# A change to a kernel

A Trainium2 kernel in Tile for eight cores. Each change is traced through the code before it is run; then its result is given, and at the end why.

## The inputs

From the reference program:

~~~python
kernel_name = 'mk_pixart_resid_d1_seqx_r8_bc4d80'
~~~

The reference program's inputs, by name, type and shape, before any split over the cores:

~~~text
x: bfloat16 [16, 128, 128]
ctx_1024: bfloat16 [16, 128, 128]
cond_1024: bfloat16 [16, 128]
L0_xcond_fusion_W: bfloat16 [128, 256]
L0_xcond_fusion_b: bfloat16 [128]
L0_xcond_ln_gamma: bfloat16 [128]
L0_xcond_ln_beta: bfloat16 [128]
L0_ffn_Wq: bfloat16 [128, 128]
L0_ffn_bq: bfloat16 [128]
L0_ffn_Wk: bfloat16 [128, 128]
L0_ffn_bk: bfloat16 [128]
L0_ffn_Wv: bfloat16 [128, 128]
L0_ffn_bv: bfloat16 [128]
L0_ffn_Wo: bfloat16 [128, 128]
L0_ffn_bo: bfloat16 [128]
L0_ffn_router_w: bfloat16 [128, 1]
L0_ffn_router_b: bfloat16 [1]
L0_ffn_W1: bfloat16 [4, 128, 512]
L0_ffn_b1: bfloat16 [4, 512]
L0_ffn_W2: bfloat16 [4, 512, 128]
L0_ffn_b2: bfloat16 [4, 128]
L0_ffn_ln1_g: bfloat16 [128]
L0_ffn_ln1_b: bfloat16 [128]
L0_ffn_ln2_g: bfloat16 [128]
L0_ffn_ln2_b: bfloat16 [128]
~~~

## The kernel

This version passes the check below.

~~~python
import numpy as np
import ml_dtypes
from concourse import mybir
ACT = mybir.ActivationFunctionType
OP = mybir.AluOpType
AX = mybir.AxisListType
BF = mybir.dt.bfloat16
F16 = mybir.dt.float16
F32 = mybir.dt.float32
I32 = mybir.dt.int32
P = 128
EPS = 1e-5
NB = 2
BIG = 1e30
_CORES = ("core_a", "core_b", "hbm")
def input_shard_spec():
    return {"x": (_CORES, None, None)}
R_COND, R_GAM, R_BET, R_FB, R_BV, R_BO, R_RW, R_G1, R_B1, R_B2 = 0, 4, 5, 6, 7, 8, 9, 10, 11, 12
NA, NBV = 6, 7
NV = NA + NBV
def _consts():
    eye = np.eye(P, dtype=np.float32)
    cen = eye - 1.0 / P
    return np.concatenate([eye, cen, -cen], 1).astype(np.float16)
def _consts2():
    t = np.zeros((P, 3 * P), np.float32)
    t[0, 0:P] = 1.0
    for c in range(2):
        t[c, P + c * P:P + (c + 1) * P] = 1.0
    return t.astype(np.float16)
def _masks():
    t = np.zeros((P, 4, P), np.float32)
    for e in range(4):
        t[e, e] = -BIG
    return t.reshape(P, 4 * P).astype(ml_dtypes.bfloat16)
def _chunksel():
    t = np.zeros((P, 4, P), np.float32)
    for c in range(4):
        t[32 + c, c] = 1.0
    return t.reshape(P, 4 * P).astype(ml_dtypes.bfloat16)
def _consts32():
    t = np.zeros((P, 8), np.float32)
    for p in range(P):
        t[p, (p % 64) // 16] = 1.0
    t[:4, 4] = [0, 1, 2, 3]
    return t
HOPS = {"PA": 197, "PD": 197, "DP": 176, "AP": 163, "AD": 152, "DA": 152, "DD": 127, "AA": 127, "AG": 61, "DG": 68,
        "GD": 70, "GA": 70, "GP": 110, "PP": 0, "GG": 60, "PG": 150}
class Sched:
    def __init__(self):
        self.free = {}
        self.events = {}
        self.units = {}
        self.fill = lambda gap: None
    def start(self, s, eng):
        return max(s[0] + (HOPS.get(s[4] + eng, 110) if s[4] else 0), self.free.get(eng, 0))
    def pick(self, s):
        y = s[1]
        if y[0] == "X":
            return min(((e, d) for e, d in y[1]), key=lambda o: self.start(s, o[0]) + o[1])
        return (y[1], y[2]) if y[0] == "F" else y
    def run(self, gens, starts, prio):
        live = []
        for i, g in enumerate(gens):
            s = [starts[i], None, g, prio[i], None]
            if self.advance(s, None):
                live.append(s)
        while live:
            moved = False
            for s in list(live):
                y = s[1]
                if y[0] == "W" and y[1] in self.events:
                    s[0], s[4] = max(s[0], self.events[y[1]]), None
                    moved = True
                    if not self.advance(s, None):
                        live.remove(s)
            if moved:
                continue
            for s in sorted(live, key=lambda s: s[0] + s[3]):
                if s[1][0] == "Q" and self.units[s[1][1]]:
                    u = min(self.units[s[1][1]])
                    self.units[s[1][1]].remove(u)
                    if u[0] > s[0]:
                        s[0], s[4] = u[0], None
                    moved = True
                    if not self.advance(s, u[1]):
                        live.remove(s)
                    break
            if moved:
                continue
            ready = [s for s in live if s[1][0] not in "WQ"]
            s = min(ready, key=lambda s: self.start(s, self.pick(s)[0]) + s[3])
            eng, dur = self.pick(s)
            st = self.start(s, eng)
            if eng == "P":
                self.fill(st - self.free.get(eng, 0))
            self.free[eng] = st + dur
            if s[1][0] != "F":
                s[0], s[4] = st + dur, eng
            if not self.advance(s, eng):
                live.remove(s)
            if eng == "P":
                self.fill(None)
    def advance(self, s, val):
        try:
            y = s[2].send(val)
            while y[0] in "SR":
                if y[0] == "S":
                    self.events[y[1]] = s[0] + 150
                else:
                    self.units[y[1]].append((s[0] + 150, y[2]))
                y = next(s[2])
            s[1] = y
            return True
        except StopIteration:
            return False
def kernel(tc, ins, outs):
    nc = tc.nc
    out = outs[0]
    V, S, PE, G = nc.vector, nc.scalar, nc.tensor, nc.gpsimd
    ctab = nc.inline_tensor(_consts(), "ctab")
    ctab2 = nc.inline_tensor(_consts2(), "ctab2")
    ctab32 = nc.inline_tensor(_consts32(), "ctab32")
    cmask = nc.inline_tensor(_masks(), "cmask")
    csel = nc.inline_tensor(_chunksel(), "csel")
    with tc.sbuf_pool(name="w", bufs=1) as wp, tc.sbuf_pool(name="t", bufs=2) as tp, tc.psum_pool(name="ps", bufs=1) as pp:
        def bank(i, name):
            return pp.tile([P, 512], F32, name=name, tag=f"k{i}", bufs=1)
        dz = wp.tile([P, 512], F16, name="dz")
        V.memset(dz[:], 0.0)
        warm = [bank(6, "warm0"), 0]
        def dummy(n):
            if warm[0] is not None:
                PE.matmul(warm[0][:, 0:n], lhsT=dz[:, 0:P], rhs=dz[:, 0:n], start=True, stop=True)
        def fill(gap):
            if gap is not None and gap > 120:
                for _ in range(min(int(gap * 0.45 / 56), 40)):
                    dummy(P)
        x_t = wp.tile([P, NB, P], BF, name="x_t")
        nc.sync.dma_start(out=x_t[:], in_=ins["x"].rearrange("b s h -> s b h"))
        cc = wp.tile([P, 3 * P], F16, name="cc")
        nc.scalar.dma_start(out=cc[:], in_=ctab[:])
        ident, cen, cneg = (cc[:, i * P:(i + 1) * P] for i in range(3))
        wctx = wp.tile([P, 4, P], BF, name="wctx")
        nc.sync.dma_start(out=wctx[:], in_=ins["ctx_1024"][0:4].rearrange("l h i -> h l i"))
        vA = wp.tile([NA, P], BF, name="vA")
        vB = wp.tile([NBV, P], BF, name="vB")
        def vload(eng, nm, t, r):
            src = ins[nm]
            src = src[:].unsqueeze(0) if len(src.shape) == 1 else src[:, :].rearrange("a b -> b a")
            eng.dma_start(out=t[r:r + 1, :], in_=src)
        nc.sync.dma_start(out=vA[0:4, :], in_=ins["cond_1024"][0:4, :])
        vload(nc.scalar, "L0_xcond_ln_gamma", vA, R_GAM)
        vload(nc.scalar, "L0_xcond_ln_beta", vA, R_BET)
        S.preload_act_table_set("sigmoid_and_others")
        for i, nm in enumerate(("L0_xcond_fusion_b", "L0_ffn_bv", "L0_ffn_bo", "L0_ffn_router_w", "L0_ffn_ln1_g", "L0_ffn_ln1_b", "L0_ffn_ln2_b")):
            if i >= 4:
                vload(nc.sync, nm, vB, i)
        cc2 = wp.tile([P, 3 * P], F16, name="cc2")
        nc.sync.dma_start(out=cc2[:], in_=ctab2[:])
        onesr, sel2 = cc2[:, 0:P], cc2[:, P:3 * P]
        fw = wp.tile([P, 2, P], BF, name="fw")
        nc.sync.dma_start(out=fw[:], in_=ins["L0_xcond_fusion_W"].rearrange("h (d i) -> h d i", d=2))
        wqkvo = wp.tile([P, 4, P], BF, name="wqkvo")
        for i, nm in ((3, "L0_ffn_Wo"), (0, "L0_ffn_Wq"), (1, "L0_ffn_Wk"), (2, "L0_ffn_Wv")):
            nc.sync.dma_start(out=wqkvo[:, i, :], in_=ins[nm][:, :])
        c32 = wp.tile([P, 8], F32, name="c32")
        nc.sync.dma_start(out=c32[:], in_=ctab32[:])
        qkb = wp.tile([P, 2, 8, 16], BF, name="qkb")
        V.memset(qkb[:], 0.0)
        V.memset(qkb[0:2, 1, :, 8:9], 1.0)
        nc.sync.dma_start(out=qkb[0:2, 0, :, 0:8], in_=ins["L0_ffn_bq"].rearrange("(g h d) -> g h d", g=2, h=8))
        nc.sync.dma_start(out=qkb[0:2, 1, :, 0:8], in_=ins["L0_ffn_bk"].rearrange("(g h d) -> g h d", g=2, h=8))
        rb = wp.tile([4, 1], BF, name="rb")
        nc.sync.dma_start(out=rb[:], in_=ins["L0_ffn_router_b"][:].unsqueeze(0).broadcast_to([4, 1]))
        b1m = wp.tile([P, 4, P], BF, name="b1m")
        nc.sync.dma_start(out=b1m[:].rearrange("p e f -> p (e f)"), in_=cmask[:])
        nc.sync.dma_start(out=b1m[32:36, :, :], in_=ins["L0_ffn_b1"].rearrange("e (c f) -> c e f", c=4))
        nmr = []
        for b in range(NB):
            t = wp.tile([P, 4, P], BF, name=f"nmr{b}")
            nc.sync.dma_start(out=t[:].rearrange("p e f -> p (e f)"), in_=csel[:])
            nmr.append(t)
        b2r = wp.tile([P, P], BF, name="b2r")
        G.memset(b2r[:], 0.0)
        nc.sync.dma_start(out=b2r[0:4, :], in_=ins["L0_ffn_b2"][:, :])
        g2b = wp.tile([P, P], BF, name="g2b")
        nc.sync.dma_start(out=g2b[:], in_=ins["L0_ffn_ln2_g"][:].unsqueeze(0).broadcast_to([P, P]))
        w1 = wp.tile([P, 4, 512], BF, name="w1")
        nc.sync.dma_start(out=w1[:], in_=ins["L0_ffn_W1"].rearrange("e i f -> i e f"))
        w2 = wp.tile([P, 4, 4, P], BF, name="w2")
        nc.sync.dma_start(out=w2[:], in_=ins["L0_ffn_W2"].rearrange("e (c f) h -> f e c h", c=4))
        mhalf = wp.tile([P, 2], F32, name="mhalf")
        G.memset(mhalf[:], -0.5)
        epsc = wp.tile([P, 1], F32, name="epsc")
        G.memset(epsc[:], EPS)
        msched = tc.manual_schedule(engines={mybir.EngineType.PE, mybir.EngineType.Activation, mybir.EngineType.DVE, mybir.EngineType.Pool})
        msched.__enter__()
        for _ in range(7):
            dummy(512)
        mvs = wp.tile([P, NB, 2], F32, name="mvs")
        vex = wp.tile([P, NB], F32, name="vex")
        rsx = wp.tile([P, NB], F32, name="rsx")
        xT = wp.tile([P, NB, P], F16, name="xT")
        xhT = wp.tile([P, NB, P], F16, name="xhT")
        wT = wp.tile([P, 4, P], BF, name="wT")
        vc = wp.tile([P, NV], F32, name="vc")
        vcb = wp.tile([P, NV], BF, name="vcb")
        nub = wp.tile([P, 4], F32, name="nub")
        gam = vc[:, R_GAM:R_GAM + 1]
        betb = vcb[:, R_BET:R_BET + 1]
        wg = wp.tile([P, 3, P], F16, name="wg")
        cg = wp.tile([P, P], F16, name="cg")
        ub = wp.tile([P, 4], F32, name="ub")
        cbr = wp.tile([P, P], F16, name="cbr")
        V.memset(cbr[:], 0.0)
        pw = bank(7, "pw")
        def xln(b):
            st = tp.tile([P, 6], F32, name=f"stx{b}")
            yield "D", 202
            V.bn_stats(out=st[:], in_=x_t[:, b, :])
            yield "D", 75
            V.bn_aggr(out=mvs[:, b, :], in_=st[:])
            yield "D", 69
            V.tensor_scalar(out=vex[:, b:b + 1], in0=mvs[:, b, 1:2], scalar1=EPS, scalar2=None, op0=OP.add)
            yield "G", 505
            G.tensor_tensor(out=rsx[:, b:b + 1], in0=vex[:, b:b + 1], in1=mhalf[:, 0:1], op=OP.pow)
            yield "S", f"xpow{b}"
            xh = tp.tile([P, P], F16, name=f"xh{b}")
            yield "D", 223
            V.tensor_scalar(out=xh[:], in0=x_t[:, b, :], scalar1=mvs[:, b, 0:1], scalar2=rsx[:, b:b + 1], op0=OP.subtract, op1=OP.mult)
            pt = bank(2 * b, f"pt{b}")
            yield "P", 110
            PE.matmul(pt[:, 0:P], lhsT=xh[:], rhs=ident, start=True, stop=True)
            yield "D", 198
            V.tensor_copy(out=xhT[:, b, :], in_=pt[:, 0:P])
            yield from layer0(b)
            yield "S", f"gates{b}"
        def prep_w0():
            yield "P", 440
            for l in range(4):
                PE.matmul(pw[:, l * P:(l + 1) * P], lhsT=wctx[:, l, :], rhs=ident, start=True, stop=True)
            yield "A", 158
            S.copy(out=wT[:, 0, :], in_=pw[:, 0:P])
            pv = bank(5, "pv")
            yield "P", 30
            PE.matmul(pv[:, 0:NA], lhsT=vA[:], rhs=ident[0:NA, 0:NA], start=True, stop=True)
            yield "D", 75
            V.tensor_copy(out=vc[:, 0:NA], in_=pv[:, 0:NA])
            yield "D", 69
            V.tensor_scalar(out=nub[:, 0:1], in0=vc[:, 0:1], scalar1=-1.0, scalar2=None, op0=OP.mult)
            yield "D", 69
            V.tensor_copy(out=vcb[:, 0:NA], in_=vc[:, 0:NA])
            yield from prep_gru()
        def prep_dma():
            yield "W", "xpow1"
            for i, nm in enumerate(("L0_xcond_fusion_b", "L0_ffn_bv", "L0_ffn_bo", "L0_ffn_router_w")):
                yield "G", 510
                vload(nc.gpsimd, nm, vB, i)
        def prep_vb():
            pv = bank(7, "pv2")
            yield "P", 30
            PE.matmul(pv[:, 0:NBV], lhsT=vB[:], rhs=ident[0:NBV, 0:NBV], start=True, stop=True)
            yield "D", 75
            V.tensor_copy(out=vc[:, NA:NV], in_=pv[:, 0:NBV])
            yield "D", 69
            V.tensor_copy(out=vcb[:, NA:NV], in_=vc[:, NA:NV])
        def prep_gru():
            yield "A", 300
            S.copy(out=wT[:, 1:4, :], in_=pw[:, P:4 * P].rearrange("p (l h) -> p l h", l=3))
            yield "D", 160
            V.tensor_scalar(out=cg[:], in0=cen, scalar1=gam, scalar2=None, op0=OP.mult)
            yield "D", 230
            V.tensor_scalar(out=wg[:], in0=wT[:, 1:4, :], scalar1=gam, scalar2=None, op0=OP.mult)
            pb = bank(7, "pb")
            yield "P", 120
            for l in range(1, 4):
                PE.matmul(pb[:, l:l + 1], lhsT=wT[:, l, :], rhs=betb, start=True, stop=True)
            PE.matmul(pb[0:1, P:2 * P], lhsT=betb, rhs=cen, start=True, stop=True)
            yield "D", 70
            V.tensor_tensor(out=ub[:, 1:4], in0=pb[:, 1:4], in1=vc[:, 1:4], op=OP.add)
            yield "D", 70
            V.tensor_scalar(out=nub[:, 1:4], in0=ub[:, 1:4], scalar1=-1.0, scalar2=None, op0=OP.mult)
            yield "D", 200
            V.tensor_copy(out=cbr[0:1, :], in_=pb[0:1, P:2 * P])
            yield "S", "wgru"
        bankB = {}
        hcrF = {}
        def gates(b, d, l, pu, i):
            a = tp.tile([P, P], F32, name=f"a{b}{d}", tag=f"a{b}{d}")
            ac = tp.tile([P, P], F32, name=f"ac{b}{d}", tag=f"ac{b}{d}")
            th = tp.tile([P, P], F32, name=f"th{b}{d}", tag=f"th{b}{d}")
            nb_ = tp.tile([P, P], F32, name=f"nb{b}{d}", tag=f"nb{b}{d}")
            yield "A", 251
            S.activation(out=a[:], in_=pu, func=ACT.Sigmoid, bias=nub[:, l:l + 1], scale=-1.0)
            yield "F", "D", 135
            V.tensor_scalar(out=ac[:], in0=a[:], scalar1=1e-8, scalar2=None, op0=OP.max)
            yield "A", 251
            S.activation(out=th[:], in_=pu, func=ACT.Tanh, bias=ub[:, l:l + 1] if l else vc[:, 0:1], scale=1.0)
            yield "R", "u", i
            yield "D", 202
            V.scalar_tensor_tensor(out=nb_[:], in0=a[:], scalar=1.0, in1=th[:], op0=OP.subtract, op1=OP.mult)
            return ac, nb_
        def after(b, d, l, ac, nb_, hprev):
            g = 2 * b + d
            h = tp.tile([P, P], F16, name=f"h{b}{d}", tag=f"h{b}{d}")
            rv = slice(None, None, -1) if d else slice(None)
            pB = bankB[g]
            ft, tk = pB[:, 2 * P:3 * P], pB[:, 0:P]
            if l > 0:
                yield "F", "P", 240
                PE.matmul(ft, lhsT=cg[:], rhs=hprev[:], start=True, stop=False)
                PE.matmul(ft, lhsT=cbr[:], rhs=onesr, start=False, stop=False)
                PE.matmul(tk, lhsT=hprev[:], rhs=cg[:], start=False, stop=False)
                PE.matmul(tk, lhsT=onesr, rhs=cbr[:], start=False, stop=False)
            yield "D", 316
            V.tensor_tensor_scan(out=h[:, rv], data0=ac[:, rv], data1=nb_[:, rv], initial=0.0, op0=OP.mult, op1=OP.add)
            yield "P", 120
            PE.matmul(ft, lhsT=cneg, rhs=h[:], start=(l == 0), stop=False)
            PE.matmul(tk, lhsT=h[:], rhs=cneg, start=False, stop=True)
            jk = tp.tile([P, P + 1], BF, name=f"jk{b}{d}", tag=f"jk{b}{d}")
            ve = tp.tile([P, 1], F32, name=f"ve{b}{d}", tag=f"ve{b}{d}")
            r = tp.tile([P, 1], F16, name=f"r{b}{d}", tag=f"r{b}{d}")
            hs = tp.tile([P, P], F32, name=f"hs{b}{d}", tag=f"hs{b}{d}")
            yield "A", 251
            S.activation(out=jk[:], in_=pB[:, 0:P + 1], func=ACT.Square, scale=P ** -0.5, accum_out=ve[:])
            yield "F", "A", 158
            S.copy(out=hs[:], in_=ft)
            yield "G", 505
            G.tensor_tensor(out=r[:], in0=ve[:], in1=mhalf[:, 0:1], op=OP.pow)
            i = yield "Q", "u"
            yield "P", 60
            pu = bank(i, f"pr{b}{d}{l}")
            PE.matmul(pu[:, 0:P], lhsT=r[:, 0:1].broadcast_to([P, P]), rhs=ident, start=True, stop=True)
            hn = tp.tile([P, P], F16, name=f"hcr{b}{d}", tag=f"hcr{b}{d}")
            yield "D", 202
            V.tensor_tensor(out=hn[:], in0=pu[:, 0:P], in1=hs[:], op=OP.mult)
            if l == 3:
                yield "R", "u", i
                return hn
            yield "P", 60
            PE.matmul(pu[:, P:2 * P], lhsT=wg[:, l, :], rhs=hn[:], start=True, stop=True)
            return hn, pu[:, P:2 * P], i
        shared0 = {}
        def layer0(b):
            i = yield "Q", "u"
            yield "P", 60
            pu = bank(i, f"pu0{b}")
            PE.matmul(pu[:, 0:P], lhsT=wT[:, 0, :], rhs=xhT[:, b, :], start=True, stop=True)
            shared0[b] = yield from gates(b, 0, 0, pu[:, 0:P], i)
        def stream(b, d):
            g = 2 * b + d
            yield "W", f"gates{b}"
            yield "W", "wgru"
            if g not in bankB:
                bankB[g] = bank(g, f"pB{g}")
                V.memset(bankB[g][:, P:P + 1], float(np.sqrt(P * EPS)))
            hn, pu, i = yield from after(b, d, 0, *shared0[b], None)
            for l in range(1, 4):
                ac, nb_ = yield from gates(b, d, l, pu, i)
                if l == 3:
                    yield "S", f"tanh{g}"
                    hn = yield from after(b, d, l, ac, nb_, hn)
                else:
                    hn, pu, i = yield from after(b, d, l, ac, nb_, hn)
            hcrF[g] = hn
            yield "S", f"h{g}"
        fT = wp.tile([P, 2, P], BF, name="fT")
        fgt = wp.tile([P, 2, P], F16, name="fgt")
        fgc = wp.tile([P, 2, P], F16, name="fgc")
        fcol = wp.tile([P, 1], F16, name="fcol")
        woT = wp.tile([P, P], BF, name="woT")
        woc = wp.tile([P, P], F16, name="woc")
        rows = wp.tile([P, 3, P], F16, name="rows")
        G.memset(rows[:], 0.0)
        wpad = wp.tile([P, 2, 16, 16], BF, name="wpad")
        rb32 = wp.tile([4, 1], F32, name="rb32")
        nmx, va, mks = [], [], []
        for b in range(NB):
            mks.append(wp.tile([P, P], BF, name=f"mk{b}"))
            G.memset(mks[b][:], 0.0)
            nmx.append(wp.tile([P, 2, 8, 16], BF, name=f"nmx{b}"))
            va.append(wp.tile([P, 16, 9], BF, name=f"va{b}"))
        def prep_late():
            pf = bank(7, "pf")
            yield "P", 352
            for d in range(2):
                PE.matmul(pf[:, d * P:(d + 1) * P], lhsT=fw[:, d, :], rhs=ident, start=True, stop=True)
                PE.matmul(pf[:, (2 + d) * P:(3 + d) * P], lhsT=fw[:, d, :], rhs=cen, start=True, stop=True)
            yield "A", 264
            S.copy(out=fT[:], in_=pf[:, 0:2 * P].rearrange("p (d h) -> p d h", d=2))
            yield "A", 358
            S.activation(out=fgc[:], in_=pf[:, 2 * P:4 * P].rearrange("p (d h) -> p d h", d=2), func=ACT.Copy, scale=gam)
            yield "D", 200
            V.tensor_scalar(out=fgt[:], in0=fT[:], scalar1=gam, scalar2=None, op0=OP.mult)
            pf2 = bank(7, "pf2")
            yield "P", 110
            PE.matmul(pf2[:, 0:P], lhsT=wqkvo[:, 3, :], rhs=ident, start=True, stop=True)
            for d in range(2):
                PE.matmul(pf2[:, P:P + 1], lhsT=fT[:, d, :], rhs=betb, start=(d == 0), stop=(d == 1))
            yield "D", 70
            V.tensor_tensor(out=fcol[:], in0=pf2[:, P:P + 1], in1=vc[:, R_FB:R_FB + 1], op=OP.add)
            yield "A", 158
            S.copy(out=woT[:], in_=pf2[:, 0:P])
            pr = bank(7, "pr")
            yield "P", 60
            PE.matmul(pr[:, 0:P], lhsT=woT[:], rhs=cen, start=True, stop=True)
            yield "A", 158
            S.copy(out=woc[:], in_=pr[:, 0:P])
            yield "P", 385
            PE.matmul(pr[0:1, P:2 * P], lhsT=fcol[:], rhs=cen, start=True, stop=True)
            PE.matmul(pr[0:1, 2 * P:3 * P], lhsT=fcol[:], rhs=ident, start=True, stop=False)
            PE.matmul(pr[0:1, 2 * P:3 * P], lhsT=vcb[:, R_B2:R_B2 + 1], rhs=ident, start=False, stop=True)
            PE.matmul(pr[0:1, 3 * P:4 * P], lhsT=vcb[:, R_BO:R_BO + 1], rhs=cen, start=True, stop=False)
            PE.matmul(pr[0:1, 3 * P:4 * P], lhsT=vcb[:, R_BV:R_BV + 1], rhs=woc[:], start=False, stop=True)
            yield "A", 400
            S.copy(out=rows[0:1].rearrange("p c h -> p (c h)"), in_=pr[0:1, P:4 * P])
            yield "S", "late"
        def prep_pool():
            yield "G", 500
            G.memset(wpad[:], 0.0)
            for i in range(2):
                yield "G", 230
                G.tensor_copy(out=wpad[:, i, :, 0:8], in_=wqkvo[:, i, :].rearrange("p (h d) -> p h d", d=8))
            for b in range(NB):
                yield "G", 300
                G.memset(nmx[b][:], 0.0)
                G.memset(va[b][:, :, 8:9], 1.0)
            yield "G", 100
            G.tensor_copy(out=rb32[:], in_=rb[:])
        def xtrans(b):
            pt = bank(7, f"ptx{b}")
            yield "P", 60
            PE.matmul(pt[:, 0:P], lhsT=x_t[:, b, :], rhs=ident, start=True, stop=True)
            yield "A", 158
            S.copy(out=xT[:, b, :], in_=pt[:, 0:P])
        def chain(*gens):
            for g in gens:
                yield from g
        def exp_table():
            for g in range(4):
                yield "W", f"tanh{g}"
            yield "A", 1283
            S.preload_act_table_set("natural_log_exp_and_others")
            yield "S", "table"
        qps, kps, kms, qp2s, srcTs, x1bs, pos, p1s, x3s, hTs, pk2s = ({} for _ in range(11))
        ys = [wp.tile([P, P], BF, name=f"y{b}") for b in range(NB)]
        every = [wp.tile([P, 8, P], BF, name=f"every{b}") for b in range(NB)]
        sc = 8 ** -0.5
        def rsq(b, nm, var):
            l = tp.tile([P, 1], F32, name=f"l{nm}{b}")
            r = tp.tile([P, 1], F32, name=f"r{nm}{b}")
            yield "A", 188
            S.activation(out=l[:], in_=var, func=ACT.Ln, bias=epsc[:], scale=1.0)
            yield "A", 94
            S.activation(out=r[:], in_=l[:], func=ACT.Exp, scale=-0.5)
            return r
        def fuse(b):
            yield "W", "late"
            yield "W", f"h{2 * b}"
            yield "W", f"h{2 * b + 1}"
            h0, h1 = hcrF[2 * b], hcrF[2 * b + 1]
            p2 = bankB[2 * b]
            yield "P", 230
            PE.matmul(p2[:, 0:P], lhsT=xT[:, b, :], rhs=cen, start=True, stop=False)
            PE.matmul(p2[:, 0:P], lhsT=onesr, rhs=rows[:, 0, :], start=False, stop=False)
            PE.matmul(p2[:, 0:P], lhsT=h0[:], rhs=fgc[:, 0, :], start=False, stop=False)
            PE.matmul(p2[:, 0:P], lhsT=h1[:], rhs=fgc[:, 1, :], start=False, stop=True)
            jk = tp.tile([P, P + 1], BF, name=f"jkf{b}")
            ve = tp.tile([P, 1], F32, name=f"vef{b}")
            rf = tp.tile([P, 1], F32, name=f"rf{b}")
            s16 = tp.tile([P, P], F16, name=f"s16{b}")
            yield "A", 251
            S.activation(out=jk[:], in_=p2[:, 0:P + 1], func=ACT.Square, scale=P ** -0.5, accum_out=ve[:])
            yield "G", 505
            G.tensor_tensor(out=rf[:], in0=ve[:], in1=mhalf[:, 0:1], op=OP.pow)
            yield "D", 258
            V.tensor_scalar(out=s16[:], in0=p2[:, 0:P], scalar1=rf[:], scalar2=None, op0=OP.mult)
            yield "P", 60
            PE.matmul(p2[:, 2 * P:3 * P], lhsT=s16[:], rhs=ident, start=True, stop=True)
            srcT = tp.tile([P, P], F16, name=f"srcT{b}")
            yield "D", 198
            V.tensor_copy(out=srcT[:], in_=p2[:, 2 * P:3 * P])
            srcTs[b] = srcT
            yield "S", f"srcT{b}"
            i = yield "Q", "s"
            yield "P", 230
            pk2 = bank(i, f"pk2{b}")
            project(pk2, 1, srcT)
            pk2s[b] = pk2[:, 0:2 * P].rearrange("p (g s) -> p g s", g=2)
            kms[b] = tp.tile([P, 4, 2, P], BF, name=f"km{b}")
            yield "S", f"pk2{b}"
            for h in range(2):
                yield "D", 392
                V.tensor_scalar(out=kms[b][:, h], in0=pk2s[b], scalar1=c32[:, h:h + 1], scalar2=None, op0=OP.mult)
            yield "S", f"kmD{b}"
            yield "W", f"kmA{b}"
            yield "R", "s", i
        def project(pj, i, srcT):
            PE.matmul(pj[:, 0:2 * P], lhsT=qkb[:, i].rearrange("p h d -> p (h d)"), rhs=sel2, start=True, stop=False)
            for g in range(2):
                PE.matmul(pj[:, g * P:(g + 1) * P], lhsT=wpad[:, i, 8 * g:8 * g + 8, :].rearrange("p h d -> p (h d)"),
                          rhs=srcT[:], start=False, stop=(g == 1))
        def masks(b):
            yield "W", f"pk2{b}"
            for h in range(2, 4):
                yield "A", 350
                S.activation(out=kms[b][:, h], in_=pk2s[b], func=ACT.Copy, scale=c32[:, h:h + 1])
            yield "S", f"kmA{b}"
        def queries(b):
            yield "W", f"srcT{b}"
            i = yield "Q", "s"
            yield "P", 230
            pq = bank(i, f"pq{b}")
            project(pq, 0, srcTs[b])
            qps[b] = tp.tile([P, 2, P], BF, name=f"qp{b}")
            qp2s[b] = tp.tile([P, 2, P], BF, name=f"qq{b}")
            yield "A", 264
            S.copy(out=qps[b][:].rearrange("p g s -> p (g s)"), in_=pq[:, 0:2 * P])
            yield "S", f"qp{b}"
            yield "R", "s", i
        def values(b):
            yield "W", f"qp{b}"
            h0, h1 = hcrF[2 * b], hcrF[2 * b + 1]
            i = yield "Q", "s"
            yield "P", 300
            p1 = bank(i, f"p1{b}")
            PE.matmul(p1[:, P:2 * P], lhsT=srcTs[b][:], rhs=wqkvo[:, 2, :], start=True, stop=True)
            PE.matmul(p1[:, 0:P], lhsT=xT[:, b, :], rhs=ident, start=True, stop=False)
            PE.matmul(p1[:, 0:P], lhsT=onesr, rhs=rows[:, 1, :], start=False, stop=False)
            PE.matmul(p1[:, 0:P], lhsT=h0[:], rhs=fgt[:, 0, :], start=False, stop=False)
            PE.matmul(p1[:, 0:P], lhsT=h1[:], rhs=fgt[:, 1, :], start=False, stop=True)
            x1bs[b] = tp.tile([P, P], F32, name=f"x1b{b}")
            yield "A", 158
            S.copy(out=va[b][:, :, 0:8], in_=p1[:, P:2 * P].rearrange("p (h d) -> p h d", d=8))
            yield "S", f"va{b}"
            yield "A", 158
            S.copy(out=x1bs[b][:], in_=p1[:, 0:P])
            yield "S", f"x1b{b}"
            yield "R", "s", i
        def attend(b, g):
            yield "W", f"qp{b}"
            yield "W", f"kmD{b}"
            yield "W", f"kmA{b}"
            qp, km, qp2 = qps[b], kms[b], qp2s[b]
            ii = []
            for hf in range(2):
                i = yield "Q", "s"
                ii.append(i)
            yield "P", 300
            s1 = [bank(ii[hf], f"s1{b}{g}{hf}") for hf in range(2)]
            for hf in range(2):
                sl = slice(64 * hf, 64 * hf + 64)
                PE.matmul(s1[hf][:], lhsT=qp[sl, g, :], rhs=km[sl, :, g, :], start=True, stop=True)
            for hf in range(2):
                yield "D", 600
                V.tensor_reduce(out=nmx[b][:, g, 4 * hf:4 * hf + 4, 8], in_=s1[hf][:].rearrange("p (h k) -> p h k", k=P), axis=AX.X, op=OP.max, negate=True)
                yield "R", "s", ii[hf]
            i = yield "Q", "s"
            yield "P", 60
            ptm = bank(i, f"ptm{b}{g}")
            PE.matmul(ptm[:, 0:P], lhsT=nmx[b][:, g].rearrange("p h d -> p (h d)"), rhs=ident, start=True, stop=True)
            yield "D", 202
            V.tensor_tensor(out=qp2[:, g, :], in0=ptm[:, 0:P], in1=qp[:, g, :], op=OP.add)
            yield "R", "s", i
            yield "W", f"va{b}"
            yield "W", "table"
            ii = []
            for hf in range(2):
                i = yield "Q", "s"
                ii.append(i)
            yield "P", 300
            s2 = [bank(ii[hf], f"s2{b}{g}{hf}") for hf in range(2)]
            for h in range(4):
                for hf in range(2):
                    sl = slice(64 * hf, 64 * hf + 64)
                    PE.matmul(s2[hf][:, h * P:(h + 1) * P], lhsT=km[sl, h, g, :], rhs=qp2[sl, g, :], start=True, stop=True)
            for hf in range(2):
                pr = tp.tile([P, 512], F16, name=f"pr{b}{hf}")
                yield "A", 480
                S.activation(out=pr[:], in_=s2[hf][:], func=ACT.Exp, scale=sc)
                yield "R", "s", ii[hf]
                yield ("F" if hf == 0 else "P"), *(("P", 150) if hf == 0 else (150,))
                if b not in pos:
                    pos[b] = bank(2 * b, f"po{b}")
                    V.memset(pos[b][:, 3 * P:3 * P + 1], float(np.sqrt(P * EPS)))
                po = pos[b]
                for h in range(4):
                    hh = 8 * g + 4 * hf + h
                    PE.matmul(po[:, hh * 9:hh * 9 + 9], lhsT=pr[:, h * P:(h + 1) * P], rhs=va[b][:, hh, :], start=True, stop=True)
            yield "S", f"pv{b}{g}"
        def attn_out(b):
            yield "W", f"pv{b}0"
            yield "W", f"pv{b}1"
            yield "W", f"x1b{b}"
            p3 = pos[b]
            po3 = pos[b][:, 0:144].rearrange("p (h d) -> p h d", d=9)
            ri = tp.tile([P, 16, 1], F32, name=f"ri{b}")
            yield "D", 165
            V.reciprocal(out=ri[:], in_=po3[:, :, 8:9])
            at = tp.tile([P, P], F16, name=f"at{b}")
            yield "D", 202
            V.tensor_tensor(out=at[:].rearrange("p (h d) -> p h d", d=8), in0=po3[:, :, 0:8], in1=ri[:].broadcast_to([P, 16, 8]), op=OP.mult)
            yield "P", 60
            PE.matmul(p3[:, P:2 * P], lhsT=at[:], rhs=ident, start=True, stop=True)
            aT = tp.tile([P, P], F16, name=f"aT{b}")
            eng = yield "X", (("A", 158), ("D", 198))
            (S.copy if eng == "A" else V.tensor_copy)(out=aT[:], in_=p3[:, P:2 * P])
            yield "P", 180
            PE.matmul(p3[:, 2 * P:3 * P], lhsT=srcTs[b][:], rhs=ident, start=True, stop=False)
            PE.matmul(p3[:, 2 * P:3 * P], lhsT=onesr, rhs=rows[:, 2, :], start=False, stop=False)
            PE.matmul(p3[:, 2 * P:3 * P], lhsT=aT[:], rhs=woc[:], start=False, stop=True)
            jk = tp.tile([P, P + 1], BF, name=f"jg{b}")
            ve = tp.tile([P, 1], F32, name=f"vg{b}")
            r = tp.tile([P, 1], F32, name=f"rg{b}")
            yield "A", 251
            S.activation(out=jk[:], in_=p3[:, 2 * P:3 * P + 1], func=ACT.Square, scale=P ** -0.5, accum_out=ve[:])
            yield "G", 505
            G.tensor_tensor(out=r[:], in0=ve[:], in1=mhalf[:, 0:1], op=OP.pow)
            t16 = tp.tile([P, P], F16, name=f"t16{b}")
            yield "D", 258
            V.tensor_scalar(out=t16[:], in0=p3[:, 2 * P:3 * P], scalar1=r[:], scalar2=None, op0=OP.mult)
            yield "P", 60
            PE.matmul(p3[:, P:2 * P], lhsT=t16[:], rhs=ident, start=True, stop=True)
            x3 = tp.tile([P, P], F16, name=f"x3{b}")
            x3s[b] = x3
            yield "D", 319
            V.tensor_scalar(out=x3[:], in0=p3[:, P:2 * P], scalar1=vc[:, R_G1:R_G1 + 1], scalar2=vc[:, R_B1:R_B1 + 1], op0=OP.mult, op1=OP.add)
            yield "P", 60
            PE.matmul(p3[0:4, 0:P], lhsT=vcb[:, R_RW:R_RW + 1].broadcast_to([P, 4]), rhs=x3[:], start=True, stop=True)
            hTs[b] = tp.tile([P, 4, 4, P], BF, name=f"hT{b}")
            yield "S", f"x3{b}"
            pkk = p3[0:4, 0:P]
            ki = tp.tile([4, P], I32, name=f"ki{b}")
            yield "D", 258
            V.tensor_scalar(out=ki[:], in0=pkk, scalar1=rb32[:], scalar2=None, op0=OP.add)
            gt = tp.tile([4, P], F32, name=f"gt{b}")
            yield "D", 263
            V.scalar_tensor_tensor(out=gt[:], in0=pkk, scalar=rb32[:], in1=ki[:], op0=OP.add, op1=OP.is_lt)
            kf = tp.tile([4, P], I32, name=f"kf{b}")
            yield "D", 202
            V.tensor_tensor(out=kf[:], in0=ki[:], in1=gt[:], op=OP.subtract)
            ke = tp.tile([4, P], I32, name=f"ke{b}")
            yield "D", 135
            V.tensor_scalar(out=ke[:], in0=kf[:], scalar1=3, scalar2=None, op0=OP.bitwise_and)
            yield "D", 396
            V.tensor_scalar(out=nmr[b][0:4], in0=ke[:].unsqueeze(1).broadcast_to([4, 4, P]), scalar1=c32[0:4, 4:5], scalar2=None, op0=OP.not_equal)
            yield "S", f"nm{b}"
            yield "G", 257
            G.tensor_scalar(out=mks[b][0:4, :], in0=nmr[b][0:4, 0, :], scalar1=-1.0, scalar2=1.0, op0=OP.mult, op1=OP.add)
            yield "S", f"mk{b}"
        def expert(b, e):
            yield "W", f"x3{b}"
            if e > 0:
                yield "W", f"nm{b}"
            i = yield "Q", "s"
            yield "P", 225
            pe_ = bank(i, f"pe{b}{e}")
            for c in range(4):
                PE.matmul(pe_[:, c * P:(c + 1) * P], lhsT=w1[:, e, c * P:(c + 1) * P], rhs=x3s[b][:], start=(c == 0), stop=False)
            yield "W", f"nm{b}"
            yield "P", 215
            PE.matmul(pe_[:], lhsT=b1m[:, e, :], rhs=nmr[b][:].rearrange("p c s -> p (c s)"), start=False, stop=True)
            o = hTs[b][:, e].rearrange("p c s -> p (c s)")
            eng = yield "X", (("A", 478), ("D", 598))
            if eng == "A":
                S.activation(out=o, in_=pe_[:], func=ACT.Relu)
            else:
                V.tensor_scalar(out=o, in0=pe_[:], scalar1=0.0, scalar2=None, op0=OP.max)
            yield "R", "s", i
            yield "S", f"hT{b}{e}"
        def combine(b):
            yield "W", f"mk{b}"
            yield "P", 110
            pz = pos[b][:, 2 * P:3 * P]
            PE.matmul(pz, lhsT=mks[b][:], rhs=b2r[:], start=True, stop=False)
            PE.matmul(pz, lhsT=x3s[b][:], rhs=ident, start=False, stop=False)
            for e in range(4):
                yield "W", f"hT{b}{e}"
                yield "P", 225
                for c in range(4):
                    PE.matmul(pz, lhsT=hTs[b][:, e, c, :], rhs=w2[:, e, c, :], start=False, stop=(e == 3 and c == 3))
            st = tp.tile([P, 6], F32, name=f"st{b}")
            mv = tp.tile([P, 2], F32, name=f"mv{b}")
            yield "D", 198
            V.bn_stats(out=st[:], in_=pz)
            yield "D", 75
            V.bn_aggr(out=mv[:], in_=st[:])
            z1 = tp.tile([P, P], F32, name=f"z1{b}")
            yield "F", "D", 263
            V.scalar_tensor_tensor(out=z1[:], in0=pz, scalar=mv[:, 0:1], in1=g2b[:], op0=OP.subtract, op1=OP.mult)
            rs = yield from rsq(b, "z", mv[:, 1:2])
            yield "D", 263
            V.scalar_tensor_tensor(out=ys[b][:], in0=z1[:], scalar=rs[:], in1=x1bs[b][:], op0=OP.mult, op1=OP.add)
            yield "G", 1500
            with tc.collective(replica_groups=[list(range(8))], shared_outs=[every[b][:]], sems=1) as c:
                (recv,) = c.sems
                inc = c.remote_dma_broadcast_einops(every[b][:], ys[b][:], remote_sem=recv, repeat="R p f -> S p R f")
                c.wait_inc(recv, inc, acquire=[every[b][:]])
            nc.sync.dma_start(out=out.rearrange("(r b) s h -> b s r h", b=NB)[b], in_=every[b][:])
        sched = Sched()
        sched.fill = fill
        sched.units = {"u": [(0, 4), (0, 5)], "s": []}
        def lend(*events, units=(), us=0, to="s"):
            for e in events:
                yield "W", e
            for _ in range(us):
                i = yield "Q", "u"
                units = units + (i,)
            for i in units:
                yield "R", to, i
        gens = [(xln(0), 0, 0), (xln(1), 0, 50), (prep_w0(), 800, 100), (stream(0, 0), 0, 0), (stream(0, 1), 0, 0), (stream(1, 0), 0, 0), (stream(1, 1), 0, 0),
                (chain(xtrans(0), xtrans(1), prep_vb(), prep_late()), 4500, 100), (prep_pool(), 4500, 300), (prep_dma(), 0, 300),
                (lend("late", units=(7,), to="u"), 0, 0), (lend("h1", units=(1,)), 0, 0), (lend("h3", units=(3,)), 0, 0), (lend("h0", "h1", us=1), 0, 0), (lend("h2", "h3", us=2), 0, 0), (exp_table(), 0, 400)]
        for b in range(NB):
            pb = 0
            gens += [(fuse(b), 0, pb), (masks(b), 0, pb), (queries(b), 0, pb), (values(b), 0, pb + 30), (attend(b, 0), 0, pb), (attend(b, 1), 0, pb + 20),
                     (attn_out(b), 0, pb - 200)] + [(expert(b, e), 0, pb + 5 * e) for e in range(4)] + [(combine(b), 0, pb - 100)]
        sched.run(*zip(*gens))
        msched.__exit__(None, None, None)
~~~

## The check

Each version is built for the chip and then run in the instruction-level simulator with its race detector on. The run must end, and the outputs must be finite and agree with the reference within bounds. A version can fail by a data race, a semaphore race, a deadlock, NaN or inf, wrong values, a read of memory that it has not written, or a refusal by the build. The simulator fills memory that was never written with NaN and refuses most reads of bytes that still belong to an earlier tile. Tile gives a tile its slot at its first write; tiles of one tag take their slots in the order in which the code first writes them, while other ready work may be reordered; a deadlock over slots is found when the kernel is built.

## Change 1, to the kernel above

~~~diff
--- before.py
+++ after.py
@@ -46,12 +46,13 @@
     return t
 HOPS = {"PA": 197, "PD": 197, "DP": 176, "AP": 163, "AD": 152, "DA": 152, "DD": 127, "AA": 127, "AG": 61, "DG": 68,
         "GD": 70, "GA": 70, "GP": 110, "PP": 0, "GG": 60, "PG": 150}
+SLOG=[]
 class Sched:
     def __init__(self):
         self.free = {}
         self.events = {}
         self.units = {}
-        self.fill = lambda gap: None
+        self.fill = lambda gap, st: None
     def start(self, s, eng):
         return max(s[0] + (HOPS.get(s[4] + eng, 110) if s[4] else 0), self.free.get(eng, 0))
     def pick(self, s):
@@ -93,14 +94,15 @@
             eng, dur = self.pick(s)
             st = self.start(s, eng)
             if eng == "P":
-                self.fill(st - self.free.get(eng, 0))
+                self.fill(st - self.free.get(eng, 0), st)
+            SLOG.append((eng, st, dur, s[2].__name__+str(s[2].gi_frame.f_locals.get('b',''))))
             self.free[eng] = st + dur
             if s[1][0] != "F":
                 s[0], s[4] = st + dur, eng
             if not self.advance(s, eng):
                 live.remove(s)
             if eng == "P":
-                self.fill(None)
+                self.fill(None, 0)
     def advance(self, s, val):
         try:
             y = s[2].send(val)
@@ -132,8 +134,8 @@
         def dummy(n):
             if warm[0] is not None:
                 PE.matmul(warm[0][:, 0:n], lhsT=dz[:, 0:P], rhs=dz[:, 0:n], start=True, stop=True)
-        def fill(gap):
-            if gap is not None and gap > 120:
+        def fill(gap, st):
+            if gap is not None and gap > 120 and st > 5000:
                 for _ in range(min(int(gap * 0.45 / 56), 40)):
                     dummy(P)
         x_t = wp.tile([P, NB, P], BF, name="x_t")
@@ -338,6 +340,8 @@
             if l == 3:
                 yield "R", "u", i
                 return hn
+            if l == 0:
+                yield "W", "wgru"
             yield "P", 60
             PE.matmul(pu[:, P:2 * P], lhsT=wg[:, l, :], rhs=hn[:], start=True, stop=True)
             return hn, pu[:, P:2 * P], i
@@ -351,7 +355,6 @@
         def stream(b, d):
             g = 2 * b + d
             yield "W", f"gates{b}"
-            yield "W", "wgru"
             if g not in bankB:
                 bankB[g] = bank(g, f"pB{g}")
                 V.memset(bankB[g][:, P:P + 1], float(np.sqrt(P * EPS)))
@@ -709,8 +712,8 @@
                 units = units + (i,)
             for i in units:
                 yield "R", to, i
-        gens = [(xln(0), 0, 0), (xln(1), 0, 50), (prep_w0(), 800, 100), (stream(0, 0), 0, 0), (stream(0, 1), 0, 0), (stream(1, 0), 0, 0), (stream(1, 1), 0, 0),
-                (chain(xtrans(0), xtrans(1), prep_vb(), prep_late()), 4500, 100), (prep_pool(), 4500, 300), (prep_dma(), 0, 300),
+        gens = [(xln(0), 0, 0), (xln(1), 0, 50), (prep_w0(), 1150, 0), (stream(0, 0), 0, 0), (stream(0, 1), 0, 0), (stream(1, 0), 0, 0), (stream(1, 1), 0, 0),
+                (chain(xtrans(0), xtrans(1), prep_vb(), prep_late()), 4500, 250), (prep_pool(), 4500, 300), (prep_dma(), 0, 300),
                 (lend("late", units=(7,), to="u"), 0, 0), (lend("h1", units=(1,)), 0, 0), (lend("h3", units=(3,)), 0, 0), (lend("h0", "h1", us=1), 0, 0), (lend("h2", "h3", us=2), 0, 0), (exp_table(), 0, 400)]
         for b in range(NB):
             pb = 0
~~~

### Trace

1. The diff in order, without judgement.
   - A module list `SLOG` is added; the `fill` default takes `(gap, st)`.
   - `run` calls `self.fill(gap, st)` and `self.fill(None, 0)`, and appends a tuple to `SLOG`.
   - `fill` issues dummies (bank 6, `warm0`) only if `st > 5000`.
   - `after` gains `yield "W", "wgru"` at `l == 0`, before the `wg` matmul; it holds unit `i` of "u" (tag k4 or k5) there.
   - `stream` loses its wait on `wgru` before `bankB` (k0 to k3).
   - `prep_w0` goes from (800, 100) to (1150, 0), and the `xtrans`/`prep_vb`/`prep_late` chain (k7) goes from priority 100 to 250.

2. Bookkeeping. `s[2]` is a suspended generator at the append, so `gi_frame` is not None, and `f_locals.get('b','')` has a default. Both calls match the two-argument `fill`; `gap is not None` is tested before the comparisons. This closes.

3. Dummies. `warm0` is written by `for _ in range(7): dummy(512)` and nothing reads it. Units handed out are 4, 5, 7, 1, 3; `pos` uses 0 and 2. Bank 6 has no other tenant, so fewer dummies change only timing.

4. Does `after` at `l == 0` now read something `prep_gru` has yet to write? Its steps: scan of `ac`, `nb_`; matmuls with `cneg` and `h`; Square on `pB[:, 0:P + 1]`; copy of `ft`; power with `mhalf`; matmul of `r` with `ident`; multiply into `hn`. The `cg`/`cbr` matmuls stand under `if l > 0`. The first reader of a `prep_gru` result is `lhsT=wg[:, l, :]`, now behind the new wait. `gates` at layer 1 reads `nub[:, 1:2]` and `ub[:, 1:2]`, written before `yield "S", "wgru"`. Closed by the new wait's position.

5. Could the wait hang while holding a unit? The streams take 4 and 5, then wait for `wgru`. `prep_w0` and `prep_gru` contain no "Q"; they use `pw`, `pv`, `pb` directly. The event therefore arrives, and later `"R", "u", i` follows each Tanh. No cycle.

6. Some reads have no event: `layer0` reads `wT[:, 0, :]`, `nub[:, 0:1]` and `vc[:, 0:1]`. Does the new `prep_w0` start still put those writes first in program order? Run the scheduler by hand.
   - xln0: D 0–202, 404–479, 606–675; G 743–1248; D 1318–1541.
   - xln1: D 202–404, 531–606, 733–802; G 1248–1753.
   - prep_w0: P 1150–1590, which is selected by score 1150.
   - xln0: P at 1717–1827. prep_w0: A copy of `wT[:, 0]` at 1787–1945. xln1: D 1823–2046. xln0: `xhT` copy 2046–2244, then unit 4, P ready at 2420.
   - prep_w0: `pv` matmul 2108–2138, D copy of `vc` 2335–2410.
   - xln0: `pu00` matmul 2420–2480, after the `wT` copy.
   - prep_w0: `nub` 2537–2606. xln0: Sigmoid 2677–2928, after `nub`.
   Every one of these writes is emitted before its reader, the nearest being `nub` by 140.

7. Tag k5: `pv` shares it with unit 5. xln1's PE step is 2222–2332 and its `xhT` copy 2606–2804; it then takes unit 5 and writes `pu01` at 2980. The only read of `pv` is the `vc` copy at 2335. So `pv` is finished with in program order before its successor's first write.

8. Continue to `wgru` and tag k7. prep_w0: `vcb` 2804–2873, A copy of `wT[:, 1:4]` 3025–3325, `cg` 3477–3637, `wg` 3930–4160, `pb` matmuls 4336–4456. The last read of `pw` is the copy at 3025, ahead of `pb`.
   xln0: Tanh 3325–3576, final D 3728–3930, event gates0 at 4080. Both b=0 streams wake and emit the memsets on `pB0` and `pB1`. `pt0`, the former tenant of k0, was last read by the copy at 2046.

9. Chain against `pb`: could `ptx0` on k7 be written before `pb`'s last read, now that stream work delays `prep_gru`?
   - stream(0,0) scan 4160–4476; stream(0,1) scan 4476–4792.
   - PE: stream(0,0) 4652–4772; stream(0,1) 4968–5088.
   - prep_w0: `ub` 4792–4862. xln1's fast D step 4862–4997. prep_w0: `nub[:, 1:4]` 4997–5067. xln1's last D step 5067–5269.
   - prep_w0: `cbr` copy ready 5194, starts at 5269, score 5269.
   - Chain: P start is 4772 after the first stream matmul (score 5022) and 5088 after the second (score 5338). While its score is 5022 the smaller scores are the stream matmul at 4968 and prep_w0 at 4997; the 4968 step is taken first and raises it to 5338.
   So the `cbr` copy at 5269 is emitted before `ptx0` at 5338. `wgru` is 5619. The margin is only 69, but the order is computed at build time, not on the chip.

10. Later k7 tenants. `ptx0`, `ptx1`, `pv2`, `pf`, `pf2`, `pr` are serial inside one chain, and unit 7 is lent only after `late`. `prep_vb` reads `vB`: the Pool loads are emitted at 1903, 2473, 3043 and 3613, before the chain's 4500 start.

11. b=1 side. gates1 is 5269 + 150 = 5419; `pB2` is set on k2 after `pt1` was read at 2606. Units 4 and 5 return at 3726 and 4355 after each layer-0 Tanh, so `pr000` and the next tile are first written after `pu00` and `pu01` were last read. `ac00` and `nb00` have two slots; stream(0,1) scans them at 4476, well before layer 2 of stream(0,0) needs that slot.

12. Does `prep_pool` still precede its unguarded readers (`wpad`, `nmx`, `va`, `rb32`)? It starts on Pool at 4500 with score 4800, and the next copy has score 5360. Its work is about 1.7 µs at priority 300, against three further layers per stream, each with a 505 power step and a 316 scan, plus `late`, before `fuse` projects. Ample room.

13. PSUM flags: `ft` starts with `start=(l == 0)` and `tk` follows with `start=False`. The Trainium skill's PSUM page says a first matmul clears bits of its whole bank, not data, so `tk` overwrites, and the column-128 value survives. Matmul order within a bank is unmoved.

14. Weighing. No certain fault was met. The riskiest access is the first write of `ptx0` in bank 7 against the `cbr` copy from `pb`, closed by scores 5269 and 5338; next is the `wg` matmul, closed by the moved wait. The forecast is a pass.

Verdict before the run: it passes the check (chance of passing: 92 in 100).

### Result

The version passed the check.

## Why change 1 passed

A near version read memory that it had not written, or went out of bounds:

~~~text
concourse.bass_interp.WorkerFailure: Worker process crashed during simulation: 1 (exit code 1), 2 (exit code 1), 3 (exit code 1), 4 (exit code 1), 5 (exit code 1), 6 (exit code 1), 7 (exit code 1), 8 (exit code 1)
Worker 1 raised RuntimeError: Attempt to read data for sbuf tensor nub_176 (id: 35) accessed memory that's uninitialized
(The other workers' errors are in this exception's `raised`, and on stderr.)
~~~

From that version to this one:

~~~diff
--- before.py
+++ after.py
@@ -713,6 +713,6 @@
             for i in units:
                 yield "R", to, i
-        gens = [(xln(0), 0, 0), (xln(1), 0, 50), (prep_w0(), 1150, 100), (stream(0, 0), 0, 0), (stream(0, 1), 0, 0), (stream(1, 0), 0, 0), (stream(1, 1), 0, 0),
-                (chain(xtrans(0), xtrans(1), prep_vb(), prep_late()), 4500, 400), (prep_pool(), 4500, 300), (prep_dma(), 0, 300),
+        gens = [(xln(0), 0, 0), (xln(1), 0, 50), (prep_w0(), 1150, 0), (stream(0, 0), 0, 0), (stream(0, 1), 0, 0), (stream(1, 0), 0, 0), (stream(1, 1), 0, 0),
+                (chain(xtrans(0), xtrans(1), prep_vb(), prep_late()), 4500, 250), (prep_pool(), 4500, 300), (prep_dma(), 0, 300),
                 (lend("late", units=(7,), to="u"), 0, 0), (lend("h1", units=(1,)), 0, 0), (lend("h3", units=(3,)), 0, 0), (lend("h0", "h1", us=1), 0, 0), (lend("h2", "h3", us=2), 0, 0), (exp_table(), 0, 400)]
         for b in range(NB):
~~~

The rule comes from the code: `Sched.run` emits whatever ready step has the smallest start plus priority, and no event orders `layer0` behind `prep_w0`. Only emission order puts the write of `nub[:, 0:1]` before the Sigmoid that takes `bias=nub[:, l:l + 1]`.

In this version `prep_w0` runs at `(prep_w0(), 1150, 0)`. After the `vc` copy ends at 2410, the `nub` step scores 2537. It beats xln(1)'s `xhT` copy (ready 2529, score 2579) and xln(0)'s Sigmoid (2677), so the write is emitted first, by 140.

The near version has priority 100 there. The `nub` step then scores 2537 + 100 = 2637, so the copy at 2579 wins and holds VectorE from 2529 to 2727. The `nub` step slips to 2727, score 2827, and the Sigmoid at 2677 is emitted before it. That is the message: the read of `nub_176` was uninitialized. The message names the tensor, not the instruction; in the code only the Sigmoid in `gates` reads `nub`, and for layers 1 to 3 that read stands behind `wgru`.

The passing kernel used 800 and 100, a start 350 earlier. The other altered number, the chain's 400 to 250, concerns bank 7 and not `nub`. The moved `wgru` wait is sound: `wg` is first read behind it.

On a chip. No chip run of this version is shown, and a pass in the simulator leaves that open.

The trace in hindsight. The forecast was right. Step 6 decided it: it found that no event guards `nub` and recounted 2537 against 2677, which is the line that the near version breaks. Step 14 nevertheless ranked `ptx0` against the `cbr` copy as riskiest.

One slip, step 9: "the smaller scores are the stream matmul at 4968 and prep_w0 at 4997". stream(0,0)'s Square also lies below 5022, at 4772 + 197 = 4969. The matmul at 4968 still goes first, so 5269 before 5338 stands.

Step 12 rested on an estimate ("Ample room"), without scores run to `fuse`. The run ended without a read of unwritten memory and its outputs agreed with the reference, so `prep_pool` likely does precede those readers in this build order.

To carry over. When start times or priorities of a hand-written build-time scheduler change, compute the emission score of each write whose reader has no event guarding it, here `nub` against the layer-0 Sigmoid, including a rival step that may take the engine in between.
